# A change to a kernel

A Trainium2 kernel in Tile. Each change is traced through the code before it is run; then its result is given, and at the end why.

## The inputs

The reference program's inputs, by name, type and shape:

~~~text
x: float32 [64, 32, 256]
ctx_1024: float32 [64, 257, 256]
mask_Bx1xSxS2_bf0: bool [64, 1, 32, 257]
L0_xattn_q_w: float32 [256, 256]
L0_xattn_q_b: float32 [256]
L0_xattn_k_w: float32 [256, 256]
L0_xattn_k_b: float32 [256]
L0_xattn_v_w: float32 [256, 256]
L0_xattn_v_b: float32 [256]
L0_xattn_o_w: float32 [256, 256]
L0_xattn_o_b: float32 [256]
L0_attn_Wq: float32 [256, 256]
L0_attn_bq: float32 [256]
L0_attn_Wk: float32 [256, 256]
L0_attn_bk: float32 [256]
L0_attn_Wv: float32 [256, 256]
L0_attn_bv: float32 [256]
L0_attn_Wo: float32 [256, 256]
L0_attn_bo: float32 [256]
L0_ffn_weight: float8_e4m3fn [256, 256]
L0_ffn_weight_scale: float32 []
L0_ffn_bias: float32 [256]
L1_xattn_w_q: float32 [256, 256]
L1_xattn_b_q: float32 [256]
L1_xattn_w_k: float32 [256, 256]
L1_xattn_b_k: float32 [256]
L1_xattn_w_v: float32 [256, 256]
L1_xattn_b_v: float32 [256]
L1_xattn_w_o: float32 [256, 256]
L1_xattn_b_o: float32 [256]
L1_attn_gate_w1: float32 [256, 64]
L1_attn_gate_b1: float32 [64]
L1_attn_gate_w2: float32 [64, 32]
L1_attn_gate_b2: float32 [32]
L1_attn_U_w: float32 [256, 32]
L1_attn_V_w: float32 [256, 32]
L1_attn_conv_w: float32 [256, 3]
L1_attn_out_w: float32 [32, 256]
L1_attn_out_b: float32 [256]
L1_ffn_router_w: float32 [256, 8]
L1_ffn_router_b: float32 [8]
L1_ffn_sw1: float32 [256, 512]
L1_ffn_sb1: float32 [512]
L1_ffn_sw2: float32 [512, 256]
L1_ffn_sb2: float32 [256]
L1_ffn_rw1: float32 [8, 256, 512]
L1_ffn_rb1: float32 [8, 512]
L1_ffn_rw2: float32 [8, 512, 256]
L1_ffn_rb2: float32 [8, 256]
~~~

## The kernel

This version passes the check below. Parts that the changes do not touch are left out, as marked.

~~~python
from contextlib import ExitStack
import concourse.bass as bass
import concourse.tile as tile
from concourse import mybir
from concourse._compat import with_exitstack
F32 = mybir.dt.float32
BF16 = mybir.dt.bfloat16
I32 = mybir.dt.int32
U8, I8 = mybir.dt.uint8, mybir.dt.int8
AF = mybir.ActivationFunctionType
ALU = mybir.AluOpType
AX = mybir.AxisListType
PSUM = bass.MemoryType.PSUM
P = 128
D = 256
NB, S, SK = 64, 32, 257
H, DH = 16, 16
NG, NT = 4, 4
GT = NT * P
NE, HID = 8, 512
# ... lines 21 to 30 left out
V_GB1, V_GB2, V_CONV, V_WS = 18, 19, 20, 26
N_VEC = 27
R_XO0, R_AO0, R_FF, R_XO1, R_GO, R_SB2, R_RB = 0, 256, 512, 768, 1024, 1280, 1536
N_ROW = 1544
N_GW1, N_U, N_V, N_RW = 0, 64, 96, 128
N_NARROW = 136
MF = (2 * NB * S) // (2 * P)
MT = MF + NE - 1
MH = 2 * MF + NE - 1
MS = 20
W1_ROW = 2 * HID + 4
T_BEFORE, T_J = 0, 256
T_Q = T_J + MH
T_ROW = T_Q + P
T_TILE = T_ROW + 1
T_SPARE = T_TILE + 32
T_COL = T_SPARE + MH
N_ROUTE = T_COL + MT
@with_exitstack
def perceiver_kernel(ctx: ExitStack, tc: tile.TileContext, a: dict, out: bass.AP):
    nc = tc.nc
    const = ctx.enter_context(tc.tile_pool(name="const", bufs=1))
    wpool = ctx.enter_context(tc.tile_pool(name="weights", bufs=2))
    small = ctx.enter_context(tc.tile_pool(name="small", bufs=3))
    ypool = ctx.enter_context(tc.tile_pool(name="y", bufs=2))
    xs = [const.tile([P, NT, D], F32, tag=f"x{g}", name=f"x{g}") for g in range(NG)]
    x_view = a["x"].rearrange("(g t p) d -> g p t d", g=NG, p=P)
    cst = const.tile([P, N_CONST], F32, tag="cst", name="cst")
    vec = const.tile([P, N_VEC], F32, tag="vec", name="vec")
    w_cur = wpool.tile([P, 4, 2, D], F32, tag="w", name="w_w_l0x")
    rows = const.tile([P, N_ROW], F32, tag="rows", name="rows")
    ident = cst[:, C_ID : C_ID + P]
    keep = cst[:, C_KEEP : C_KEEP + P]
    m2 = cst[:, C_M2 : C_M2 + 2]
    fold = cst[:, C_R : C_R + 32]
    def row(at, n=D):
        return rows[:, at : at + n]
    ident_bf = const.tile([P, P], BF16, tag="identbf", name="ident_bf")
    in_order = [False]
    all_in_order = [False]
    def kept(ins):
        return tc.keep_in_program_order(ins) if in_order[0] else ins
    class InOrder:
        def __init__(self, engine):
            self.engine = engine
        def __getattr__(self, name):
            def issue(*args, **kw):
                ins = getattr(self.engine, name)(*args, **kw)
                return tc.keep_in_program_order(ins) if all_in_order[0] else ins
            return issue
    vector, scalar, gpsimd, sync = (
        InOrder(e) for e in (nc.vector, nc.scalar, nc.gpsimd, nc.sync)
    )
    shared_bank = [None]
    def mm(ps, **args):
# ... lines 86 to 92 stand in the diff
        mv = small.tile([P, n, 2], F32, tag="mv", name="mv")
        for t in range(n):
            vector.bn_stats(st[:, t, :], x[:, t0 + t, :])
        if apart:
            yield
        for t in range(n):
            vector.bn_aggr(mv[:, t, :], st[:, t, :])
        ve = small.tile([P, n], F32, tag="ve", name="ve")
        vector.tensor_scalar(ve, mv[:, :, 1], EPS, None, ALU.add)
        half = small.tile([P, n], I32, tag="half", name="half")
        vector.tensor_scalar(half, ve.bitcast(I32), 1, None, ALU.logical_shift_right)
# ... lines 104 to 109 stand in the diff
            if eng is vector:
                vector.tensor_tensor(sq, r, r, ALU.mult)
                vector.scalar_tensor_tensor(sq, sq, -0.5, ve, ALU.mult, ALU.mult)
                vector.scalar_tensor_tensor(rn, sq, 1.5, r, ALU.add, ALU.mult)
            else:
                gpsimd.tensor_tensor(sq, r, r, ALU.mult)
                gpsimd.tensor_tensor(sq, sq, ve, ALU.mult)
                gpsimd.tensor_scalar(sq, sq, -0.5, 1.5, ALU.mult, ALU.add)
                gpsimd.tensor_tensor(rn, sq, r, ALU.mult)
            r = rn
        if by_act:
            off = small.tile([P, n], F32, tag="off", name="off")
            gpsimd.tensor_scalar(off, mv[:, :, 0], -1.0, 1.0, ALU.mult, ALU.mult)
            gpsimd.tensor_tensor(off, off, r, ALU.mult)
        yield
        if y is None:
            y = ypool.tile([P, n, D], F32, tag="y", name="y")
        for t in range(n):
            if by_act:
                scalar.activation(
                    y[:, t, :],
                    x[:, t0 + t, :],
                    AF.Identity,
                    bias=off[:, t : t + 1],
                    scale=r[:, t : t + 1],
                )
            else:
                vector.tensor_scalar(
                    y[:, t, :],
                    x[:, t0 + t, :],
                    mv[:, t, 0:1],
                    r[:, t : t + 1],
                    ALU.subtract,
                    ALU.mult,
                )
            if t == 1 and n > 2:
                yield
        return y
    def finish(pieces):
        while True:
            try:
                next(pieces)
            except StopIteration as end:
                return end.value
    def ring(pool, *tags):
        count = [0]
        def get(shape, name, dt=F32):
            tag = tags[count[0] % len(tags)]
            count[0] += 1
            return pool.tile(shape, dt, tag=tag, name=name, bufs=1)
        return get
    def either(*tags):
        count = [0]
        def get(shape, name, dt=F32):
            tag = tags[count[0] % len(tags)]
            count[0] += 1
            pool = later_psum[0] if tag in ("b3", "b4") else psum
            return pool.tile(shape, dt, tag=tag, name=name, bufs=1)
        return get
    def transposed(y, bank, yT):
        for pair in range(y.shape[1] // 2):
            ps = bank([P, 2, 2 * P], "psT")
            for c in range(2):
                for i in range(2):
                    turn(
                        ps[:, c, i * P : (i + 1) * P],
                        y[:, 2 * pair + i, c * P : (c + 1) * P],
                        ident,
                    )
            scalar.copy(yT[:, :, pair * 2 * P : (pair + 1) * 2 * P], ps)
        return yT
    def proj(ps, w, rhs):
        for k in range(2):
            mm(ps, lhsT=w(k), rhs=rhs(k), start=(k == 0), stop=(k == 1))
    attention = ExitStack()
    sb = attention.enter_context(tc.tile_pool(name="at", bufs=1))
    psum = attention.enter_context(tc.tile_pool(name="at_p", bufs=1, space=PSUM))
    pair_pool = ExitStack()
    pair_psum = pair_pool.enter_context(tc.tile_pool(name="at_pair", bufs=1, space=PSUM))
    later_psum = []
    vb_places = ("vb0", "vb1", "vb2", "vb3")
    wide = ("f0", "f1", "f2", "f3", "f4", "f5")
    def small_attentions(layers, first_loads, decode, sides, load_layer1, layer1):
        cos, sin = (cst[:, at : at + S] for at in (C_COS, C_SIN))
        cosq, sinq = (cst[:, at : at + S] for at in (C_COSQ, C_SINQ))
        m4r = cst[:, C_M4R : C_M4R + 4]
        NBT = GT // S
        v_rows = nc.dram_tensor("v_rows", (2, NG, GT, D), F32, kind="Internal").ap()
        pa = ring(psum, "b0", "b1", "b2")
        po = ring(psum, "b6", "b7")
        yTs, kvTs = ring(sb, *wide[0:2]), ring(sb, *wide[2:4])
        near_, part_, far_ = (
            ring(sb, "n0", "n1"), ring(sb, "p0", "p1"), ring(sb, "r0", "r1", "r2"),
        )
        sc_, e_, eT_ = ring(sb, "sc0", "sc1"), ring(sb, "e0", "e1", "e2"), ring(sb, "eT0", "eT1")
        qT_, o_, cT_ = ring(sb, "q0", "q1"), ring(sb, "o0", "o1"), ring(sb, "c0", "c1")
        vbs = []
        for i in range(2):
            vbs.append([])
            for half in range(2):
                vb = sb.tile([P, NBT // 2, 4, 4, DH], F32, tag=vb_places[2 * i + half], name="vb")
                vbs[i].append(vb)
        masks = []
        def mask(which):
            at = C_CAUSAL[which]
# ... lines 215 to 228 stand in the diff
            gpsimd.tensor_tensor(xs[g][:, t], xs[g][:, t], row(layer["o_row"]), ALU.add)
        def group(n, kvT):
            layer, g = order[n]
            return dict(layer, n=n, g=g, kvT=kvT)
        def opened(it):
            yT = transposed(it["y"], pa, yTs([P, 2, GT], "yT"))
            it["yT"] = yT
            if not it["from_ctx"]:
                it["kvT"] = yT
        def rotated(it, i, c):
            src, cs, sn = (
                (it["kvT"], cos, sin) if i == 1 else (it["yT"], cosq, sinq)
            )
            place = "kT" if i == 1 else "qT"
            if c == 0:
                it[place] = kT_all if i == 1 else qT_([P, 2, GT], "qT")
            dst = it[place]
            w, v0 = it["w"], it["v0"]
            ps = pa([P, GT], "ps_qk")
            proj(ps, lambda k: w[:, i, k, c * P : (c + 1) * P], lambda k: src[:, k, :])
            def by_place(table):
                return table.rearrange("p (o q) -> p o q", o=1).to_broadcast([P, 16, S])
# ... lines 251 to 257 stand in the diff
            far = far_([P, GT], "far")
# ... lines 259 to 265 stand in the diff
            else:
                vector.scalar_tensor_tensor(
                    by_seq(near), by_seq(ps), bias, by_place(cs), ALU.add, ALU.mult
                )
            return lambda: gpsimd.tensor_tensor(dst[:, c, :], near, far, ALU.add)
        def spread_keys(it, half, c, part):
            if (c, part) == (0, 0):
                it["kb"][half] = sb.tile(
                    [P, 2, NBT // 2, 4, S], F32, tag=f"kb{half}", name="kb"
                )
            kb, kT = it["kb"][half], it["kT"]
            src = kT[:, c, half * D : (half + 1) * D].rearrange("p (b k) -> p b k", k=S)
            for h in range(2 * part, 2 * part + 2):
                mine = m4r[:, h : h + 1]
                if h != 1:
                    scalar.activation(kb[:, c, :, h, :], src, AF.Copy, scale=mine)
                else:
                    gpsimd.tensor_scalar(
                        kb[:, c, :, h, :], src, mine, 1.0, ALU.mult, ALU.mult
                    )
        def values(it, pair):
            if pair == 0:
                it["v"] = sb.tile([P, NT, D], F32, tag=wide[5], name="v")
            v, kvT, w = it["v"], it["kvT"], it["w"]
            ps_v = pa([P, 2, D], "ps_v")
            for i in range(2):
                t = 2 * pair + i
                proj(
                    ps_v[:, i, :],
                    lambda k: kvT[:, k, t * P : (t + 1) * P],
                    lambda k: w[:, 2, k, :],
                )
            scalar.copy(v[:, 2 * pair : 2 * pair + 2, :], ps_v)
            rows_g = v_rows[it["i"], it["g"]]
            sync.dma_start(
                out=rows_g[pair * D : (pair + 1) * D].rearrange("(t p) d -> p t d", p=P),
                in_=v[:, 2 * pair : 2 * pair + 2, :],
            )
        def blocks(it, half):
            vb = vbs[it["n"] % 2]
            it["vb"] = vb
            rows_h = v_rows[it["i"], it["g"]][half * D : (half + 1) * D].rearrange(
                "(b k) d -> k b d", k=S
            )
            for h in range(4):
                sync.dma_start(
                    out=vb[half][S * h : S * (h + 1), :, h].rearrange("k b g e -> k b (g e)"),
                    in_=rows_h[:, :, 64 * h : 64 * (h + 1)],
                )
        def scores(now, t):
            qT, kb = now["qT"], now["kb"][t // 2]
            pair_bank = pair_psum.tile([P, 2, 512], F32, tag="b34", name="pair_bank")
            for half in range(2):
                rows_h = slice(64 * half, 64 * half + 64)
                for b in range(4):
                    mm(
                        pair_bank[b * S : (b + 1) * S, half, 0:D],
                        lhsT=eye[rows_h],
                        rhs=masks[now["i"]][rows_h].rearrange("p h k -> p (h k)"),
# ... lines 325 to 328 left out
            for c in range(2):
                for b in range(4):
                    for half in range(2):
                        rows_h, at = slice(64 * half, 64 * half + 64), t * P + b * S
                        mm(
                            pair_bank[b * S : (b + 1) * S, half, c * P : (c + 1) * P],
# ... lines 335 to 344 left out
            sc = sc_([P, H, S], "sc")
            vector.tensor_tensor(
                sc.rearrange("p (r h) k -> p r h k", r=2),
# ... lines 348 to 352 left out
            scalar.activation(e, sc, AF.Exp)
            return {"now": now, "t": t, "e": e}
# ... lines 355 to 357 left out
            vector.reciprocal(sm, sm)
            tile_s["sm"] = sm
        def turned(tile_s):
            ps_t = psum.tile([P, 4, P], F32, tag="b5", name="ps_t")
            for hg in range(4):
                turn(
                    ps_t[:, hg, :],
                    tile_s["e"][:, 4 * hg : 4 * hg + 4, :].rearrange("p h k -> p (h k)"),
                    ident,
                )
            eT = eT_([P, 4, P], "eT")
            scalar.copy(eT, ps_t)
            tile_s["eT"] = eT
        def context(tile_s):
            t, eT = tile_s["t"], tile_s["eT"]
            vb = tile_s["now"]["vb"][t // 2]
            ps_o = po([P, 4, 4, DH], "ps_o")
            for hg in range(4):
                for b in range(4):
                    mm(
                        ps_o[b * S : (b + 1) * S, hg],
                        lhsT=eT[:, hg, b * S : (b + 1) * S],
                        rhs=vb[:, 4 * (t % 2) + b, :, hg, :],
                        start=True,
                        stop=True,
                        skip_group_check=True,
                    )
            o = o_([P, H, DH], "o")
            vector.tensor_tensor(
                o,
                ps_o.rearrange("p g h e -> p (g h) e"),
                tile_s["sm"][:, :, None].to_broadcast([P, H, DH]),
                ALU.mult,
            )
            tile_s["o"] = o.rearrange("p h e -> p (h e)")
        def by_feature(tile_s):
            v0 = tile_s["now"]["v0"]
            ps_c = po([P, 2, P], "ps_c")
            for c in range(2):
                turn(ps_c[:, c, :], tile_s["o"][:, c * P : (c + 1) * P], ident)
            cT = cT_([P, 2, P], "cT")
            for c in range(2):
                scalar.activation(
                    cT[:, c, :], ps_c[:, c, :], AF.Identity, bias=vec[:, v0 + 4 + c : v0 + 5 + c]
                )
            tile_s["cT"] = cT
        def project(tile_s):
            now, cT = tile_s["now"], tile_s["cT"]
            ps_p = po([P, D], "ps_p")
            proj(ps_p, lambda k: cT[:, k, :], lambda k: now["w"][:, 3, k, :])
            x = xs[now["g"]][:, tile_s["t"], :]
            vector.tensor_tensor(x, ps_p, x, ALU.add)
        order = [(layer, g) for layer in layers for g in range(NG)]
        last = len(order) - 1
        in_order[0] = all_in_order[0] = True
# ... lines 413 to 443 stand in the diff
        for add in adds[2:]:
# ... lines 445 to 456 stand in the diff
                after = coming
# ... lines 458 to 473 stand in the diff
                kb_now = None
                if n <= last:
                    if t < 2:
                        kb_now = (now, 1, t)
# ... lines 478 to 484 stand in the diff
                if kb_now:
                    spread_keys(*kb_now, 0)
                if line[4]:
                    project(line[4])
# ... lines 489 to 505 stand in the diff
                if kb_now:
                    spread_keys(*kb_now, 1)
                if after is None:
# ... lines 509 to 523 stand in the diff
                    later_psum.append(
                        attention.enter_context(tc.tile_pool(name="at_late", bufs=1, space=PSUM))
                    )
                if line[2]:
# ... lines 528 to 536 stand in the diff
                line = [None] + line[:-1]
            now = after
        shared_bank[0] = ring(psum, "b0", "b1")
    w_next = wpool.tile([P, 4, 2, D], F32, tag="w", name="w_w_l0a")
    def first_loads():
        def row_load(at, n=D):
            sync.dma_start(
                out=rows[:, at : at + n], in_=a["rows"][at : at + n].partition_broadcast(P)
            )
        sync.dma_start(out=xs[0], in_=x_view[0])
        sync.dma_start(out=w_cur[:, 1], in_=a["w_l0x"][:, 1])
        yield
        sync.dma_start(out=cst, in_=a["consts"])
        sync.dma_start(out=vec, in_=a["vecs"])
        for i in (0, 2):
# ... lines 552 to 564 stand in the diff
            yield
            for k in range(i, i + 2):
                sync.dma_start(out=w_next[:, k], in_=a["w_l0a"][:, k])
        yield
        row_load(R_SB2, D + NE)
    w8 = sb.tile([P, 2, D], BF16, tag="w8", name="w8")
    raw = sb.tile([P, 2 * D], I8, tag="raw", name="raw")
    def decode_fp8():
        scratch = sb.tile([P, 2 * D], F32, tag="yT", name="scratch")
        bits = scratch.bitcast(I32)
        vector.tensor_copy(bits, raw)
        yield
        vector.tensor_scalar(
            bits, bits, 20, 0x87F00000, ALU.logical_shift_left, ALU.bitwise_and
        )
        yield
        scalar.activation(
            w8.rearrange("p c d -> p (c d)"), scratch, AF.Identity, scale=2.0**120
        )
        yield
    pending = []
    def catch_up():
        while pending:
            pending.pop(0)()
    def linear(g, by_act=False):
        x = xs[g]
        y = yield from norm_steps(g)
        for t in range(NT // 2):
            gpsimd.tensor_tensor(x[:, t], x[:, t], row(R_FF), ALU.add)
        yield
        am = small.tile([P, NT], F32, tag="am", name="am")
        vector.tensor_reduce(am, y, AX.X, ALU.max, apply_absolute_value=True)
        xsc = small.tile([P, NT], F32, tag="xsc", name="xsc")
        rsc = small.tile([P, NT], F32, tag="rsc", name="rsc")
        osc = small.tile([P, NT], F32, tag="osc", name="osc")
        def scales():
            vector.tensor_scalar(xsc, am, 1e-12, 1.0 / 448.0, ALU.max, ALU.mult)
            vector.reciprocal(rsc, xsc)
            vector.tensor_scalar(osc, xsc, vec[:, V_WS : V_WS + 1], None, ALU.mult)
        pending.append(scales)
        for t in range(NT // 2, NT):
            gpsimd.tensor_tensor(x[:, t], x[:, t], row(R_FF), ALU.add)
        yield
        def scaled(ts):
            for t in ts:
                if by_act:
                    scalar.activation(y[:, t], y[:, t], AF.Copy, scale=rsc[:, t : t + 1])
                else:
                    gpsimd.tensor_scalar(
                        y[:, t], y[:, t], rsc[:, t : t + 1], 1.0, ALU.mult, ALU.mult
                    )
        scaled(range(2 if by_act else NT))
        yield
        qs, qTs = [], []
        def rounded(pair):
# ... lines 620 to 626 left out
            qs.append(q)
# ... lines 628 to 630 left out
            pending.append(sums)
        def by_feature(pair):
# ... lines 633 to 638 left out
            qTs.append(qT)
        def outputs(pair):
# ... lines 641 to 647 left out
            for i in range(2):
                t = 2 * pair + i
                x = xs[g][:, t, :]
# ... lines 651 to 654 left out
        if by_act:
            scaled(range(2, NT))
# ... lines 657 to 668 left out
    def shared_place():
        if not shared_w:
            shared_w.append(wpool.tile([P, 2, 4, D], F32, tag="w", name="w_shared"))
        return shared_w[0]
    def mixer(g, ts, eng=None, by_act=True, early=False):
        n, t0, N = len(ts), ts[0], len(ts) * P
        x = xs[g]
        lent = shared_place() if early else None
        steps = norm_steps(g, eng, True, ts, by_act, lent[:, 1] if early else None)
        next(steps)
        yield
        next(steps)
        yield
        if n > 2:
            next(steps)
            yield
        y = finish(steps)
        for t in ts:
            gpsimd.tensor_tensor(x[:, t], x[:, t], row(R_GO), ALU.add)
# ... lines 688 to 707 left out
        mm(ps, lhsT=gw2, rhs=hub[0:64], start=True, stop=True)
# ... lines 709 to 713 left out
        for c in range(2):
            ps = shared_bank[0]([P, N], "ps_d")
            mm(ps, lhsT=gow[:, c * P : (c + 1) * P], rhs=hub[0:96], start=True, stop=True)
# ... lines 717 to 728 left out
            pending.append(
                lambda dst=dst, src=src, last=tap(2): vector.scalar_tensor_tensor(
                    dst[:, :, 0 : S - 1], src[:, :, 1:S], last, dst[:, :, 0 : S - 1], ALU.mult, ALU.add
# ... lines 732 to 735 left out
            conv.append(got)
# ... lines 737 to 748 left out
    nt_all = NG * NT
# ... lines 750 to 764 left out
    def feature_rows(g):
        i = g // 2
        if ("yT", i) not in yTs:
            yTs["yT", i] = sb.tile([P, 2, 2, GT], F32, tag=vb_places[i], name=f"yT{i}")
        return yTs["yT", i][:, g % 2]
    def normed(g, ts, eng=None, by_act=True):
        n, t0 = len(ts), ts[0]
        x = xs[g]
        steps = norm_steps(g, eng, True, ts, by_act)
        next(steps)
        yield
        next(steps)
        yield
        if n > 2:
            next(steps)
            yield
        y = finish(steps)
# ... lines 782 to 784 left out
        for t in ts:
# ... lines 786 to 796 left out
        at = g * NT + t0
# ... lines 798 to 803 left out
    def choose(t0, n):
        def part(name, tag, shape, dt=F32):
            return routed(name, tag, [P, nt_all, *shape], dt)[:, t0 : t0 + n]
        lg, pe = part("lg", "fq1", [NE]), part("pe", "fqT0", [NE])
# ... lines 808 to 818 left out
        left = part("left", "f4", [NE])
        best = [part(f"best{i}", ("f5", "o1")[i], [NE]) for i in range(2)]
# ... lines 821 to 837 left out
        vector.tensor_tensor(part("chosen", "c0", [NE], BF16), *best, ALU.add)
    hid_bank, out_bank = either("b3", "b4"), ring(psum, "b2", "b6")
    hidden_rows = {}
    def shared_hidden(g, c):
        if g not in hidden_rows:
            if g < 2:
                hidden_rows[g] = sb.tile([P, 4, GT], F32, tag=vb_places[2 + g], name="hT")
            else:
                both = sb.tile([P, 2, 4, GT], F32, tag="kb1", name="hT")
                hidden_rows[2], hidden_rows[3] = both[:, 0], both[:, 1]
        ps = hid_bank([P, GT], "ps_sh")
# ... lines 849 to 851 left out
    def shared_outputs(g, t):
# ... lines 853 to 855 left out
        for c in range(4):
            mm(
# ... lines 858 to 863 left out
        if t % 2 == 1:
            x = xs[g][:, t - 1 : t + 1, :]
            owed.append(lambda: vector.tensor_tensor(x, ps, x, ALU.add))
    out_rows = [None]
    owed = []
    def settle(n=None):
        for _ in range(len(owed) if n is None else n):
            owed.pop(0)()
    hidden_units = iter([(g, c) for g in range(NG) for c in range(4)])
    output_units = iter([(g, t) for g in range(NG) for t in range(NT)])
    def fill_hidden(n):
        for _ in range(n):
            shared_hidden(*next(hidden_units))
    def fill_outputs(n):
        for _ in range(n):
            shared_outputs(*next(output_units))
    plan = {}
    def planned():
        def at(piece, *turns):
            for k in turns:
                plan.setdefault(k, []).append(lambda: next(piece, None))
# ... lines 885 to 889 left out
        for g in range(2):
            k = 16 * g
            at(
                mixer(g, range(NT), early=True),
                *range(k + 24, k + 29), k + 30, k + 31, k + 33, k + 34, k + 36, k + 37,
            )
        norms = [normed(g, range(NT)) for g in range(3)]
        at(mixer(2, range(NT)), 52.5, 53, 54, 54, 55, 56, 57, 58, 59, 60, 61)
# ... lines 898 to 900 left out
        plan.setdefault(66, []).append(lambda: fill_hidden(1))
        at(norms[2], 62, 63, 64, 65)
        plan[65].append(lambda: fill_hidden(1))
        plan[66].append(lambda: fill_hidden(2))
        last_pieces.extend(norms[1:])
        last_pieces.append(normed(3, range(2)))
# ... lines 907 to 910 left out
    def cross_attention(loaded):
        nt = NG * NT
# ... lines 913 to 920 left out
        v_, own_ = ring(sb, "e0", "e1", "e2"), ring(sb, "o0", "o1")
# ... lines 922 to 926 left out
        count = [0]
        def exponentials():
            i = count[0] % 6
            count[0] += 1
# ... lines 931 to 959 left out
        def queries(yT, c, qT):
            ps = pkv([P, GT], "ps_q")
# ... lines 962 to 965 left out
        def by_feature(y):
            return transposed(y, pkv, sb.tile([P, 2, GT], F32, tag="yT", name="yT"))
# ... lines 968 to 1012 left out
        def scores(tile_s, b):
            mask, qb, kT = tile_s["mask"], tile_s["qb"], tile_s["kT"]
            banks = [psc([P, SK], "ps_s") for _ in range(4)]
            for c in range(2):
                for r in range(4):
                    rows_r, at = slice(32 * r, 32 * r + 32), 64 * ((r % 2) ^ c)
                    mm(
# ... lines 1020 to 1047 left out
            tile_s["e"].append(e)
            def weights():
                vector.reciprocal(sm, sm)
                gpsimd.tensor_tensor(
                    tile_s["last"][:, b, :], e[:, :, S1], sm, ALU.mult
# ... lines 1053 to 1058 left out
        def spread(tile_s):
            tile_s["spread"] = []
            for j in range(2):
                x = lx_[j]([P, 8, S], "lx")
                gpsimd.tensor_tensor(
                    x,
                    tile_s["last"].rearrange("p b (c j) -> p (b c) j", j=2)[:, :, j : j + 1].to_broadcast([P, 8, S]),
# ... lines 1066 to 1068 left out
                tile_s["spread"].append(x)
        def last_keys(tile_s):
            ps = pkv([P, 4, 2, S], "ps_le")
            for j in range(2):
                mm(
# ... lines 1074 to 1104 left out
        def turned(tile_s, b, half, eT, by_act=False):
            e = tile_s["e"][b]
            ps_t = psum.tile([P, 2, 2, P], F32, tag="b5", name="ps_t")
            for i in range(2):
                for kc in range(2):
                    turn(
                        ps_t[:, i, kc, :],
                        e[:, 2 * half + i, kc * P : (kc + 1) * P],
                        ident,
                    )
            eT.append(eT_[half]([P, 2, 2, P], "eT"))
            if by_act:
                scalar.copy(eT[half], ps_t)
            else:
                vector.tensor_copy(eT[half], ps_t)
        def context(tile_s, b, eT, v):
            if b == 0:
                tile_s["own"] = own_([P, 2, 4, S], "own")
            if b % 2 == 0:
                tile_s["ps_o"] = psum.tile([P, 2, 2, 2, S], F32, tag="b7", name="ps_o")
            ps_o = tile_s["ps_o"]
            for c in range(2):
                for kc in range(2):
                    for pair in range(4):
                        at, of = 32 * pair, 64 * (pair % 2)
                        mm(
# ... lines 1131 to 1149 left out
        def project(tile_s):
# ... lines 1151 to 1153 left out
            x = xs[tile_s["g"]][:, tile_s["t"], :]
# ... lines 1155 to 1163 left out
        fetched.append(fetch_context(1))
        now = fetched.pop(0)
        last_column(now)
        mask_rows(now)
        for piece in range(4):
            keys(now, piece)
# ... lines 1170 to 1172 left out
        qT = qT_([P, 2, GT], "qT")
# ... lines 1174 to 1178 left out
        def side_work(g):
            yield from linear(g)
            yield
            y = yield from norm_steps(g)
            def bias(t):
                gpsimd.tensor_tensor(xs[g][:, t], xs[g][:, t], row(R_XO1), ALU.add)
# ... lines 1185 to 1191 left out
            qT_next[0] = qT_([P, 2, GT], "qT")
# ... lines 1193 to 1197 left out
        done, before = None, None
        weights, own_heads = None, None
        for i in range(nt + 2):
            g, t = divmod(i, NT)
            after = None
            if i < nt:
                if t == 0:
                    side = side_work(g + 1) if g + 1 < NG else iter(())
                now.update(g=g, t=t, e=[], qb=qb_next)
                now["last"] = last_([P, 4, 4], "last")
                if i + 2 < nt:
                    fetched.append(fetch_context(i + 2))
                elif i + 2 == nt:
                    load_shared()
                if i + 1 < nt:
                    after = fetched.pop(0)
            else:
                now = None
# ... lines 1216 to 1220 left out
            for b in range(4 if i <= nt else 0):
# ... lines 1222 to 1232 left out
                run(NT * i + b - 0.5)
# ... lines 1234 to 1238 left out
                if i > 0:
                    next(side, None)
                run(NT * i + b)
                if after is not None:
                    if b == 0:
                        last_column(after)
                    if b == 2:
                        mask_rows(after)
                    if t < NT - 1 and b >= 2:
                        qb_next.append(head_blocks(qT_next[0], t + 1, b - 2))
                    if t == NT - 1 and b == 3:
                        qb_next = [head_blocks(qT_next[0], 0, c) for c in range(2)]
                    keys(after, b)
                if now is not None:
                    weights = scores(now, b)
                if i == 0:
                    next(side)
# ... lines 1256 to 1261 left out
            done, before, now = before, now, after
# ... lines 1263 to 1267 left out
    def load_layer1():
        w_layer1.append(wpool.tile([P, 4, 2, D], F32, tag="w", name="w_w_l1x"))
# ... lines 1270 to 1279 left out
    def first_sides():
        steps = linear(0, True)
        yield next(steps)
        yield
        yield next(steps)
        yield next(steps)
        yield next(steps)
        catch_up()
        yield next(steps)
        yield
        yield next(steps)
        yield catch_up()
        yield
        yield next(steps)
        yield next(steps)
        catch_up()
        yield next(steps)
        yield
        finish(steps)
        steps = norm_steps(0, apart=True)
        yield next(steps)
        yield next(steps)
        yield
        first_y.append(finish(steps))
        for t in range(NT):
            gpsimd.tensor_tensor(xs[0][:, t], xs[0][:, t], row(R_XO1), ALU.add)
    first_y = []
    layer1 = cross_attention(w_layer1)
    small_attentions(
        [
            {"i": 0, "w": w_cur, "v0": V_L0[0], "from_ctx": True, "o_row": R_XO0},
            {"i": 1, "w": w_next, "v0": V_L0[1], "from_ctx": False, "o_row": R_AO0},
# ... lines 1312 to 1319 left out
    finish(layer1)
    def mixture():
# ... lines 1322 to 1324 left out
        pm = ring(psum, "b5", "b7")
        ph, po = either("b3", "b4", "b0"), ring(psum, "b2", "b6", "b1")
        places = {}
        def carved(tag, shape, name, dt=F32, size=256):
# ... lines 1329 to 1335 left out
            part = whole[:, at : at + n]
            if dt is not F32:
                part = part.bitcast(dt)
            if len(shape) == 2:
                part = part.rearrange("p (a b) -> p a b", b=shape[1])
            return part
# ... lines 1342 to 1383 left out
        finish(late)
# ... lines 1385 to 1387 left out
        mm(ps_k, lhsT=before_bf[:, 0, :], rhs=chosen, start=True, stop=False)
        for s in range(1, nt):
            mm(
# ... lines 1391 to 1400 left out
        mm(ps_n, lhsT=before_bf[:, 1, :], rhs=many, start=True, stop=True)
# ... lines 1402 to 1437 left out
        behind = carved("mu0", [MT, NE], "behind", size=SK)[0:1]
        columns = rc[0:1, T_COL : T_COL + MT][:, :, None].to_broadcast([1, MT, NE])
        gpsimd.tensor_tensor(
            behind, columns, ends[:, 0:1, :].to_broadcast([1, MT, NE]), ALU.subtract
        )
        gpsimd.tensor_scalar(behind, behind, 0.0, 1.0, ALU.is_ge, ALU.mult)
# ... lines 1444 to 1450 left out
        gpsimd.tensor_tensor(behind, behind, of_odd, ALU.subtract)
        whose = carved("mu1", [MT], "whose", size=SK)[0:1]
        gpsimd.tensor_tensor(behind[:, :, 0:4], behind[:, :, 0:4], behind[:, :, 4:8], ALU.add)
        gpsimd.tensor_tensor(behind[:, :, 0:2], behind[:, :, 0:2], behind[:, :, 2:4], ALU.add)
        gpsimd.tensor_tensor(whose, behind[:, :, 0], behind[:, :, 1], ALU.add)
        whose_i = carved("mu1", [MT], "whose_i", I32)[0:1]
        gpsimd.tensor_scalar(whose_i, whose, float(NE - 1), 1.0, ALU.min, ALU.add)
        apart = carved("w8", [NE], "apart")
        vector.scalar_tensor_tensor(apart, past, -2.0, alone, ALU.mult, ALU.add)
# ... lines 1460 to 1465 left out
        vector.tensor_tensor(place, place, by_expert(apart), ALU.mult)
# ... lines 1467 to 1477 left out
        part = carved("lv0", [2, n2], "part")
        vector.tensor_copy(part, part_i)
# ... lines 1480 to 1482 left out
        hTr_, og_ = ring(sb, "q0", "q1"), ring(sb, "e0", "e1", "e2", "eT1")
# ... lines 1484 to 1499 left out
        def first_weights(j):
            its[j]["e"] = e = nc.values_load(
# ... lines 1502 to 1505 left out
                skip_runtime_bounds_check_because="least of 7 and a count, plus 1",
# ... lines 1507 to 1522 left out
        vector.tensor_tensor(
            in_tile,
            part[:, 0, :, None].to_broadcast([P, n2, MH]),
# ... lines 1526 to 1528 left out
        adds = wide_a[:, n2 * MH :].rearrange("p (k a m) -> p k a m", a=2, m=MH)
        scalar.activation(adds[:, :, 1], in_tile, AF.Copy, scale=rc[:, T_ROW : T_ROW + 1])
        vector.tensor_tensor(
            adds[:, :, 0],
# ... lines 1533 to 1539 left out
        for i in range(0, n2, per):
            at = ats([P, per, P], "at", BF16)
            vector.tensor_tensor(
                at,
                part[:, 1, i : i + per, None].to_broadcast([P, per, P]),
# ... lines 1545 to 1549 left out
            for k in range(per):
                mm(
                    ps_i.rearrange("p a m -> p (a m)"),
                    lhsT=at[:, k, :],
                    rhs=adds[:, i + k].rearrange("p a m -> p (a m)"),
# ... lines 1555 to 1571 left out
        spare = carved("lv1", [MH], "spare")
        vector.scalar_tensor_tensor(
            spare,
# ... lines 1575 to 1581 left out
        vector.scalar_tensor_tensor(write_i, row1, -1.0, spare, ALU.add, ALU.add)
# ... lines 1583 to 1610 left out
        def outputs(it):
            n, hT, w2, b2 = it["n"], it["hT"], it["w2"], it["b2"]
            ps = po([P, n, D], "ps_o")
            for i in range(n):
                for c in range(4):
                    mm(
# ... lines 1617 to 1624 left out
            for i in range(n):
# ... lines 1626 to 1632 left out
                for earlier in written:
                    tc.declare_no_dep(wrote.ins, earlier, reason="no two places have one row")
                tc.keep_in_program_order(wrote)
                written.append(wrote.ins)
# ... lines 1637 to 1640 left out
        count = nc.values_load(
# ... lines 1642 to 1646 left out
        with tc.If(count > MS):
# ... lines 1648 to 1674 left out
        whole = sb.tile([P, 4, NT, D], F32, tag="kb0", name="r")
        r = [(whole[:, 0], whole[:, 1]), (whole[:, 2], whole[:, 3])]
        r_ = ring(sb, *wide[0:4])
        r += [tuple(r_([P, NT, D], "r") for _ in range(2)) for _ in range(2)]
# ... lines 1679 to 1681 left out
        def weight(g, which, t):
            at = which * nt + g * NT + t
            return pw[:, at : at + 1]
        def by_scalar(g, which):
            if g == NG - 1 and which == 1:
                return ()
            return range(NT) if which or g == NG - 1 else range(2, NT)
# ... lines 1689 to 1693 left out
        def sum_up(g):
            for which in range(2):
                for t0 in range(0, NT, 2):
                    if t0 in by_scalar(g, which):
                        x = xs[g][:, t0 : t0 + 2, :]
                        vector.tensor_tensor(x, x, r[g][which][:, t0 : t0 + 2, :], ALU.add)
                    else:
                        for t in range(t0, t0 + 2):
                            x = xs[g][:, t, :]
# ... lines 1703 to 1705 left out
                    if which == 1:
                        sync.dma_start(
                            out=out_view[g][:, t0 : t0 + 2], in_=xs[g][:, t0 : t0 + 2]
# ... lines 1709 to 1757 left out
def _layouts(i):
# ... lines 1759 to 1763 left out
    def low(v, at=0):
# ... lines 1765 to 1772 left out
    head, half, pair = j % P // 64 * 8 + j // P * 4 + j % 32 // 8, j % 64 // 32, j % 8
    by_half, by_pair = head * DH + half * 8 + pair, head * DH + 2 * pair + half
# ... lines 1775 to 1779 left out
    got = {
        "consts": _constants(),
        "x": i["x"].reshape(NB * S, D),
        "ctx32T": square(i["ctx_1024"][:, :S].reshape(NB * S, D).T)
        .reshape(P, 2, NG, GT)
# ... lines 1785 to 1788 left out
        "w_l0x": np.stack([square(m) for m in (q[:, by_half], k[:, by_half], v[:, by_head], o)], 1),
# ... lines 1790 to 1817 left out
    for layer, names, order in (
        ("L0_xattn", ("q_b", "k_b", "v_b"), by_half),
        ("L0_attn", ("bq", "bk", "bv"), by_pair),
    ):
        bq, bk, bv = (i[f"{layer}_{n}"] for n in names)
        vecs += [cols(b) for b in (bq[order], bk[order], bv)]
# ... lines 1824 to 1838 left out
def kernel(**inputs):
# ... lines 1840 to 1845 left out
    for name, m in layouts.items():
        arrays[f"in_{name}"] = m
        args[name] = nc.dram_tensor(f"in_{name}", m.shape, mybir.dt.from_np(m.dtype), kind="ExternalInput").ap()
# ... lines 1849 to 1853 left out
~~~

## The check

Each version is built for the chip and then run in the instruction-level simulator with its race detector on. The run must end, and the outputs must be finite and agree with the reference within bounds. A version can fail by a data race, a semaphore race, a deadlock, NaN or inf, wrong values, a read of memory that it has not written, or a refusal by the build. The simulator fills memory that was never written with NaN and refuses most reads of bytes that still belong to an earlier tile. Tile gives a tile its slot at its first write; tiles of one tag take their slots in the order in which the code first writes them, while other ready work may be reordered; a deadlock over slots is found when the kernel is built.

## Change 1, to the kernel above

~~~diff
--- before.py
+++ after.py
@@ -86,7 +86,7 @@
         return kept(nc.tensor.matmul(ps, **args))
     def turn(ps, src, eye):
         return kept(nc.tensor.transpose(ps, src, eye))
-    def norm_steps(g, eng=None, apart=False, ts=range(NT), by_act=False, y=None):
+    def norm_steps(g, eng=None, apart=False, ts=range(NT), by_act=False, y=None, split=False):
         x = xs[g]
         n, t0 = len(ts), ts[0]
         st = small.tile([P, n, 6], F32, tag="st", name="st")
@@ -104,6 +104,8 @@
         r0 = small.tile([P, n], I32, tag="r0", name="r0")
         vector.tensor_scalar(r0, half, -1.0, float(0x5F3759DF), ALU.mult, ALU.add)
         r = r0.bitcast(F32)
+        if split:
+            yield
         for _ in range(3):
             sq = small.tile([P, n], F32, tag="sq", name="sq", bufs=6)
             rn = small.tile([P, n], F32, tag="rn", name="rn", bufs=6)
@@ -215,14 +217,14 @@
             mk = sb.tile([P, 8, S], BF16, tag=f"lx{which}", name=f"mk{which}")
             scalar.copy(mk, cst[:, at : at + S][:, None, :].to_broadcast([P, 8, S]))
             masks.append(mk)
-        def clear(vb, engine):
-            engine.memset(vb.rearrange("p b h g e -> p (b h g e)"), 0.0)
-        def fetch(n):
+        def clear(vb):
+            gpsimd.memset(vb.rearrange("p b h g e -> p (b h g e)"), 0.0)
+        def fetch(n, queue=sync):
             layer, g = order[n]
             if not layer["from_ctx"]:
                 return None
             kvT = kvTs([P, 2, GT], "kvT")
-            sync.dma_start(out=kvT, in_=a["ctx32T"][g])
+            queue.dma_start(out=kvT, in_=a["ctx32T"][g])
             return kvT
         def add_bias(n, t):
             layer, g = order[n]
@@ -251,7 +253,8 @@
             def by_seq(tile_):
                 return tile_.rearrange("p (b q) -> p b q", q=S)
             bias = vec[:, v0 + 2 * i + c : v0 + 2 * i + c + 1]
-            part = part_([P, GT], "part")
+            spare = (it["n"], i) == (0, 1)
+            part = sb.tile([P, GT], F32, tag=f"sc{c}", name="part") if spare else part_([P, GT], "part")
             vector.scalar_tensor_tensor(
                 by_seq(part), by_seq(ps), bias, by_place(sn), ALU.add, ALU.mult
             )
@@ -259,7 +262,7 @@
             for at in range(0, P, S):
                 queue = scalar if (it["n"], i, c) == (0, 0, 1) and at >= 2 * S else sync
                 queue.dma_start(out=far[at : at + S, :], in_=part[at ^ S : (at ^ S) + S, :])
-            near = near_([P, GT], "near")
+            near = sb.tile([P, GT], F32, tag=f"e{c}", name="near") if spare else near_([P, GT], "near")
             if it["n"] > 0:
                 scalar.activation(near, ps, AF.Identity, bias=bias)
                 gpsimd.tensor_tensor(by_seq(near), by_seq(near), by_place(cs), ALU.mult)
@@ -413,31 +416,35 @@
         shared_bank[0] = pa
         kT_all = sb.tile([P, 2, GT], F32, tag=wide[4], name="kT")
         eye = sb.tile([P, S], BF16, tag="eye", name="eye")
+        blank = sb.tile([P, GT], BF16, tag="e2", name="blank")
+        vector.memset(blank, 0.0)
+        idle = psum.tile([P, GT], F32, tag="b5", name="idle")
+        for _ in range(14):
+            mm(idle, lhsT=blank[:, 0:P], rhs=blank, start=True, stop=True)
         loads = first_loads()
         next(loads)
         it = group(0, fetch(0))
         next(loads)
         after = group(1, fetch(1))
-        next(loads)
-        for half in range(2):
-            clear(vbs[0][half], vector)
-            clear(vbs[1][half], gpsimd)
+        for vb in vbs[0] + vbs[1]:
+            clear(vb)
         scalar.copy(ident_bf, ident)
         mask(0)
         it["y"] = finish(norm_steps(order[0][1], vector))
         it["kb"] = [None, None]
-        adds = [rotated(it, 1, 0)]
+        adds = [rotated(it, 1, c) for c in range(2)]
         opened(it)
         mask(1)
         vector.tensor_tensor(eye, ident[:, 0:S], ident[:, 64 : 64 + S], ALU.add)
-        steps = norm_steps(order[1][1], vector, apart=True)
+        steps = norm_steps(order[1][1], vector, apart=True, split=True)
         next(steps)
-        adds.append(rotated(it, 1, 1))
+        next(steps)
         adds[0]()
         for part in range(2):
             spread_keys(it, 0, 0, part)
         adds.append(rotated(it, 0, 0))
         adds.append(rotated(it, 0, 1))
+        next(steps)
         adds[1]()
         for part in range(2):
             spread_keys(it, 0, 1, part)
@@ -445,12 +452,13 @@
             add()
         for pair in range(2):
             values(it, pair)
+        next(loads)
+        coming_kvT = fetch(2, scalar)
+        blocks(it, 0)
         after["y"] = finish(steps)
-        for half in range(2):
-            blocks(it, half)
         now = it
         line = [None] * 5
-        adds = []
+        adds, side = [], None
         layer1_loads = load_layer1()
         for n in range(len(order) + 1):
             if n > 0:
@@ -458,16 +466,28 @@
             if after is not None:
                 after["kb"] = [None, None]
             kvT = coming = None
+            if n == 0:
+                kvT = coming_kvT
+            earlier = side
             if n + 2 <= last:
-                side = norm_steps(order[n + 2][1], None if n else vector, apart=True)
+                opening = n == 0
+                side = norm_steps(
+                    order[n + 2][1], None if n else vector, apart=True, split=opening
+                )
             else:
                 side = sides
-            def prepare(at):
-                if n + 2 <= last and at:
+            def prepare(count):
+                y = None
+                for _ in range(count if n + 2 <= last else 0):
                     try:
                         next(side)
                     except StopIteration as end:
-                        return end.value
+                        y = end.value
+                return y
+            ahead, behind = {
+                0: ((0, 0, 0, 0), (0, 0, 1, 0)),
+                1: ((0, 0, 1, 2), (0, 1, 0, 0)),
+            }.get(n, ((0, 1, 0, 1), (1, 0, 1, 0)))
             for t in range(NT):
                 if line[2]:
                     turned(line[2])
@@ -478,7 +498,7 @@
                     elif after is not None:
                         kb_now = (after, 0, t - 2)
                 due, adds = adds, []
-                if t == 0:
+                if t == 0 or n == 0:
                     for add in due:
                         add()
                     due = []
@@ -489,17 +509,25 @@
                 if after is None:
                     next(layer1, None)
                 else:
-                    y = prepare(t % 2 == 1)
+                    if n == 1 and t == 0:
+                        next(earlier)
+                    elif n == 1 and t == 1:
+                        after["y"] = finish(earlier)
+                    y = prepare(ahead[t])
                     adds.append(rotated(after, *((1, 0), (1, 1), (0, 0), (0, 1))[t]))
+                    if n < 2 and t == 1:
+                        opened(after)
                 if line[3]:
                     by_feature(line[3])
-                prepare(t % 2 == 0)
+                prepare(behind[t])
+                if (n, t) == (1, 0):
+                    next(earlier)
                 if n + 2 > last:
                     next(side, None)
                     next(side, None)
                 if n > 0:
                     add_bias(n - 1, t)
-                if n > 0 and (t % 2 == 0 or n + 2 > last):
+                if n > 0 and (n, t) != (1, 0) and (t % 2 == 0 or n + 2 > last):
                     next(decode, None)
                 for add in due:
                     add()
@@ -509,15 +537,16 @@
                     next(layer1, None)
                 elif t % 2 == 0:
                     values(after, t // 2)
-                    if (n, t) == (0, 0):
-                        opened(after)
                 elif t == 3:
                     for half in range(2):
                         blocks(after, half)
                     if n + 2 <= last:
                         coming = group(n + 2, kvT)
-                        coming["y"] = y
-                        opened(coming)
+                        if n > 0:
+                            coming["y"] = y
+                            opened(coming)
+                if (n, t) == (0, 1):
+                    blocks(now, 1)
                 line[0] = scores(now, t) if n <= last else None
                 if (n, t) == (last, NT - 1):
                     pair_pool.close()
@@ -528,9 +557,11 @@
                     context(line[2])
                 if line[1]:
                     sums(line[1])
-                if t == 0 and n + 2 <= last:
+                if (n, t) == (1, 0):
+                    next(earlier)
+                if t == 0 and 0 < n <= last - 2:
                     kvT = fetch(n + 2)
-                elif n < 3:
+                elif n < 3 and (n, t) != (0, 0):
                     next(loads, None)
                 elif n >= last - 2:
                     next(layer1_loads, None)
@@ -552,13 +583,17 @@
             sync.dma_start(out=w_cur[:, i], in_=a["w_l0x"][:, i])
         sync.dma_start(out=xs[1], in_=x_view[1])
         yield
-        sync.dma_start(out=xs[2], in_=x_view[2])
-        sync.dma_start(out=w_cur[:, 3], in_=a["w_l0x"][:, 3])
+        scalar.dma_start(out=xs[2], in_=x_view[2])
+        scalar.dma_start(out=w_cur[:, 3], in_=a["w_l0x"][:, 3])
+        yield
         row_load(R_XO0)
+        yield
         sync.dma_start(out=xs[3], in_=x_view[3])
         yield
         sync.dma_start(out=raw, in_=a["w_fp8"])
-        for at in (R_AO0, R_FF, R_XO1, R_GO):
+        yield
+        row_load(R_AO0)
+        for at in (R_FF, R_XO1, R_GO):
             yield
             row_load(at)
         for i in range(0, 4, 2):
~~~

### Trace

1. Hunks in order.
- `norm_steps` gains `split`, one more `yield` after `r0`.
- `clear` always uses gpsimd; `fetch` gains `queue`.
- `rotated`: for `(n, i) == (0, 1)`, `part` goes to tag `sc{c}` and `near` to tag `e{c}`.
- Opening: `blank` (tag e2, BF16 [128,512]), `idle` (PSUM b5) and 14 matmuls; both key rotations before `opened(it)`; third `next(loads)` moved after `values`; `coming_kvT = fetch(2, scalar)`; only `blocks(it, 0)`.
- Loop: `earlier`, `prepare(count)`, tables `ahead`/`behind`; `opened(after)` at t=1 for n<2; `blocks(now, 1)` at (0,1); decode skipped at (1,0); the `loads` branch gains `(n, t) != (0, 0)`.
- `first_loads`: xs[2] and w_cur[:,3] on scalar, with more yields around XO0 and xs[3].

2. `blank` and `idle`. Each matmul takes lhsT [128,128] BF16 and rhs [128,512] BF16, giving 512 fp32 per partition, 2048 B, exactly one bank. The Trainium skill's PSUM page caps a matmul output at one bank, so this is legal. `blank` is written by `vector.memset(blank, 0.0)` first. Nothing reads `idle`; b5 is next written by `turned`, on TensorE too. e2 holds 2048 B for `e` and `blank` needs 1024 B.

3. Do the borrowed tags block each other? Program order is kept. `part` for c=0,1 sits in sc0,sc1 and is read by the `far` DMAs. `near` sits in e0,e1 and is read by `adds[0]()` and `adds[1]()`, both before the first `scores`, which is what next writes sc0 and e0. `far` takes r0, r1, r2, then r0 for the fourth rotation; `adds[0]()` precedes that rotation in the code. No circular wait. The sizes are all 2048 B.

4. `fetch(2, scalar)`: kvTs alternates f2, f3, f2. Group 0's kvT in f2 is read by the two key rotations and `values(it, pair)`, all earlier in the code. n=0 uses `kvT = coming_kvT`; n=1 fetches group 3 at t=0 into f3 after its turn's `values(after, 0)`, but group 1's kvT was last read at n=0, t=2. Free.

5. Generator counts for norms. With apart and split the stops are A (stats), S (seed), C (Newton), D (half of y), then return.
- Order[1]: `next`, `next` reach A, S; the later `next` reaches C; `finish` completes.
- Group 2, made at n=0: `behind[2]=1` gives A. At (1,0) the three `next(earlier)` give S, C, D; at (1,1) `finish(earlier)` returns y just before `opened(after)`.
- Group 3, n=1, no split: behind[1] gives A, ahead[2] C, ahead[3]=2 gives D and the return, so `y` is set for `coming["y"] = y`.
- n from 2 on: (0,1,0,1) and (1,0,1,0) give four calls, as before.
The y slots (2): group 2 takes group 0's, group 3 takes group 1's, which `opened` read at n=0, t=1. yT: f0, f1, f0, f1, each last read a group earlier. These all hold.

6. Could early adds at n=0 overwrite kT before `spread_keys` reads it? At t=1 the due add writes kT[:,0]; `(now, 1, 0)` read that part at t=0. At t=1 the read is c=1, whose overwrite is due at t=2. `(after, 0, 0)` at t=2 reads c=0, written at t=1. Ordered correctly.

7. `blocks(now, 1)` at (0,1) fills vb[1], read by `context` for tiles t=2,3, which enter `line` later. Both `values` writes to `v_rows` come before. Good.

8. Now the loads generator. Pieces in the new text:
1: xs[0], w_cur 1. 2: cst, vec, w_cur 0 and 2, xs[1]. 3: xs[2], w_cur 3. 4: R_XO0. 5: xs[3]. 6: raw. 7: R_AO0. 8: R_FF. 9: R_XO1. 10: R_GO. 11: w_next 0,1. 12: w_next 2,3. 13: `row_load(R_SB2, D + NE)`.
Thirteen calls are needed. Before the diff: xs[2], w_cur 3, XO0 and xs[3] were one piece, then raw, four rows, two weight pieces and SB2, eleven in all.

9. Calls made. Opening: three `next(loads)`. In the loop: n=0, t=0 is excluded by `(n, t) != (0, 0)`; t=1,2,3 issue 4, 5, 6. n=1: t=0 takes the `fetch` branch; t=1,2,3 issue 7, 8, 9. n=2: t=0 takes `fetch`; t=1,2,3 issue 10, 11, 12. n=3 and later fail `n < 3`. Total 3 + 9 = 12, one short of 13. The old code made 3 + 9 = 12 calls against 11 needed. The spare call is gone and the need rose by two.

10. Is piece 13 run elsewhere? `loads` is local to `small_attentions`, and its whole loop is printed or in the diff. The last branch advances `layer1_loads`, another generator, and nothing finishes `loads` after the loop. So `rows[:, 1280:1544]`, that is D + NE = 264 columns up to N_ROW, is not written by `first_loads`. Lines 1270 to 1279 of `load_layer1` are left out; they cannot resume `loads`, and a second load of the same columns would have been redundant in the passing code.

11. Who reads them? R_SB2 (256 columns) and R_RB (8 columns) occupy that range. The exact reading lines are left out in `normed`, but the constants are named apart from the others and the passing code loads them on purpose. Pieces 4 to 12 arrive in time: XO0 at (0,1) before `add_bias(0,0)` at n=1, raw at (0,3) before decode at (1,2), xs[3] at (0,2) before its norm, w_next complete at (2,3) before group 4's rotations at n=3.

12. Weighing. Norm, slot, kT and bank checks all close. The missing thirteenth call is certain on every schedule: the last row load is never issued, so the later use of the shared bias and router bias reads SBUF that nobody wrote. NaN would follow from those bytes, but the unwritten read comes first. The forecast is a read of memory never written, with NaN as the nearest alternative label.

Verdict before the run: it reads memory that it has not written, or goes out of bounds (chance of passing: 4 in 100).

### Result

The version read memory that it had not written, or went out of bounds.

~~~text
RuntimeError: Attempt to read data for sbuf tensor rows_74 (id: 13) accessed memory that's uninitialized
~~~

## Trying a fix

Steps 8, 9 and 10 found this fault: `rows_74` is the `rows` tile, and its columns 1280:1544 await the thirteenth `next(loads)`, one more than is made. The repair can supply that call; the loop's guard does so and keeps every new piece of `first_loads` separate.

~~~diff
--- before.py
+++ after.py
@@ -562,5 +562,5 @@
                 if t == 0 and 0 < n <= last - 2:
                     kvT = fetch(n + 2)
-                elif n < 3 and (n, t) != (0, 0):
+                elif n < 4 and (n, t) != (0, 0):
                     next(loads, None)
                 elif n >= last - 2:
~~~

At n=3, t=0 still takes `fetch`; t=1 issues piece 13, and t=2,3 meet an exhausted generator whose default `None` is harmless. Pieces 1 to 12 keep their places, and `layer1_loads` starts only at n=5. The columns are written before the later mixer and router stages. No tile or space is added. The remaining risk is a second fault in a left-out late stage that this early stop hid. Chance of passing: 90 in 100.

The patched version passed the check.

The run confirms that one more reachable `next(loads)` ends the fault, and it showed no second fault; the patched version was not run on a chip. The patch cures it: piece 13 is issued at (3,1), later than its old turn. It gives up no part of the change. Removing one of the two added stops, such as the `yield` between `row_load(R_XO0)` and the load of `xs[3]`, would be another place to mend, not tried here; `raw` and `R_AO0` were already separate pieces before the change. That the readers come later leans on left-out lines.

## Why change 1 failed

A generator issues only the pieces that its `next` calls reach, and a default of `None` hides a surplus call but does not make up for a missing one. This is plain Python counting, taken from the code. Before the change one call was spare, which protected the last load. A chip would be harmed too (not run): the DMA is missing from the program, so those columns would hold whatever SBUF held before.

The trace in hindsight. Steps 8 and 9 decided it and hold, as do the 264 columns of step 10. The norm stops of step 5, the kT order of step 6 and the arrival times of step 11 also recount. Step 10 leaned on left-out lines of `load_layer1`, and step 11 inferred the reader from the names `R_SB2` and `R_RB`. The message bears out that part of `rows` was never written, but it gives no columns and so does not name the reader. The patched version leaves the borrowed tags, `idle` and the norm schedule as they are and passes, which settles those doubts for the simulator only.

To carry over. When a change adds a `yield` to a load generator or skips a turn that advances it, count the pieces against the `next` calls over the whole loop, and check that the last piece is still reached.
